# A change to a kernel

A Trainium2 kernel in Tile. Each change is traced through the code before it is run; then its result is given, and at the end why.

## The inputs

From the reference program:

~~~python
kernel_name = 'mk_decoder_postln_d2_seqx_r4_93d3ae'
~~~

The reference program's inputs, by name, type and shape:

~~~text
x: float32 [4, 512, 256]
ctx_1024: float32 [4, 512, 256]
mask_BxSxS2_bk1: bool [4, 512, 512]
L0_attn_fwd_in_proj_w: float32 [1024, 256]
L0_attn_fwd_conv_w: float32 [512, 4]
L0_attn_fwd_conv_b: float32 [512]
L0_attn_fwd_x_proj_w: float32 [48, 512]
L0_attn_fwd_dt_proj_w: float32 [512, 16]
L0_attn_fwd_dt_proj_b: float32 [512]
L0_attn_fwd_A_log: float32 [512, 16]
L0_attn_fwd_D: float32 [512]
L0_attn_fwd_out_proj_w: float32 [256, 512]
L0_attn_bwd_in_proj_w: float32 [1024, 256]
L0_attn_bwd_conv_w: float32 [512, 4]
L0_attn_bwd_conv_b: float32 [512]
L0_attn_bwd_x_proj_w: float32 [48, 512]
L0_attn_bwd_dt_proj_w: float32 [512, 16]
L0_attn_bwd_dt_proj_b: float32 [512]
L0_attn_bwd_A_log: float32 [512, 16]
L0_attn_bwd_D: float32 [512]
L0_attn_bwd_out_proj_w: float32 [256, 512]
L0_attn_ln_gamma: float32 [256]
L0_attn_ln_beta: float32 [256]
L0_xattn_w_q: float32 [16, 256, 64]
L0_xattn_w_k: float32 [16, 256, 64]
L0_xattn_w_v: float32 [16, 256, 64]
L0_xattn_w_o: float32 [1024, 256]
L0_xattn_b_o: float32 [256]
L0_xattn_gamma: float32 [256]
L0_xattn_beta: float32 [256]
L0_ffn_shared_up: float32 [1, 256, 1024]
L0_ffn_shared_down: float32 [1, 1024, 256]
L0_ffn_routed_up: float32 [8, 256, 1024]
L0_ffn_routed_down: float32 [8, 1024, 256]
L0_ffn_router_w: float32 [256, 8]
L1_attn_Wq: float32 [256, 256]
L1_attn_bq: float32 [256]
L1_attn_Wk: float32 [256, 256]
L1_attn_bk: float32 [256]
L1_attn_Wv: float32 [256, 256]
L1_attn_bv: float32 [256]
L1_attn_Wo: float32 [256, 256]
L1_attn_bo: float32 [256]
L1_attn_Wq_lsr: float32 [16, 16, 32]
L1_attn_Wk_lsr: float32 [16, 16, 32]
L1_xattn_W_Q: float32 [16, 256, 16]
L1_xattn_W_K: float32 [16, 256, 16]
L1_xattn_W_V: float32 [16, 256, 16]
L1_xattn_g_w: float32 [256, 256]
L1_xattn_g_b: float32 [256]
L1_xattn_out_w: float32 [256, 256]
L1_xattn_out_b: float32 [256]
L1_ffn_t_emb: float32 [4, 256]
L1_ffn_sw1: float32 [256, 512]
L1_ffn_sb1: float32 [512]
L1_ffn_sw3: float32 [256, 512]
L1_ffn_sb3: float32 [512]
L1_ffn_sw2: float32 [512, 256]
L1_ffn_sb2: float32 [256]
L1_ffn_w1: float32 [8, 256, 256]
L1_ffn_b1: float32 [8, 256]
L1_ffn_w2: float32 [8, 256, 256]
L1_ffn_b2: float32 [8, 256]
~~~

## The kernel

This version passes the check below. Parts that the changes do not touch are left out, as marked.

~~~python
from contextlib import ExitStack
import numpy as np
import concourse.bass as bass
import concourse.tile as tile
from concourse import mybir
from concourse._compat import with_exitstack
F32 = mybir.dt.float32
R32 = mybir.dt.float32r
U8 = mybir.dt.uint8
BF = mybir.dt.bfloat16
U32 = mybir.dt.uint32
I32 = mybir.dt.int32
# ... lines 13 to 16 left out
B, S, D = 4, 512, 256
NT = B * S
P = 128
TB = S // P
# ... lines 21 to 23 left out
NE = 8
# ... lines 25 to 52 left out
def layernorm4(nc, k, y, out, name):
    mv = k.small.tile([P, TB, 2], F32, name="ln_mv")
    for i in range(TB):
        st = k.small.tile([P, 6], F32, name="ln_st")
        nc.vector.bn_stats(st, y[:, i, :])
        nc.vector.bn_aggr(mv[:, i, :], st)
    r = rstd_of(nc, k.small, mv[:, :, 1], TB, k.nhalf, EPS, "ln", k)
    for i in range(TB):
        nc.vector.tensor_scalar(out[:, i, :], y[:, i, :], mv[:, i, 0:1], r[:, i : i + 1], ALU.subtract, ALU.mult)
def to_T(nc, k, x, name, pool, psum, tag, bufs=None, psum_bufs={}, tag_=None):
    xT = pool.tile([P, D // P, S], F32, name=name, tag=tag_ or name, bufs=bufs)
    for c in range(D // P):
        ps = psum.tile([P, S], F32, name=name + "_ps", tag=tag, **psum_bufs)
        for i in range(TB):
            nc.tensor.transpose(ps[:, i * P : (i + 1) * P], x[:, i, c * P : (c + 1) * P], k.ident)
        if c % 2:
            nc.scalar.copy(xT[:, c, :], ps)
# ... lines 70 to 89 left out
def mamba_pre(nc, tc, k, a, b, di, m, big, med, ps, dram):
# ... lines 91 to 94 left out
    src = a["xT"] if di == 0 else a["xTr"]
    nc.sync.dma_start(out=m.xT, in_=src[:, b, :].rearrange("(c p) t -> p c t", p=P))
# ... lines 97 to 119 left out
    nc.scalar.copy(dlb, pd)
# ... lines 121 to 127 left out
    nc.scalar.copy(m.C, pt)
# ... lines 129 to 146 left out
def mamba_scan(nc, tc, k, a, di, m, big, med, ps):
# ... lines 148 to 156 left out
    for n in range(NST + 1):
# ... lines 158 to 161 left out
        for c in range(4):
# ... lines 163 to 174 left out
            if len(late) > 1 or n == NST and c == 3:
                add(*late.pop(0))
# ... lines 177 to 223 left out
def softmax_rows(nc, k, sp, n, bias, scale, smp, small, name, z, bufs=3):
    sm = smp.tile([P, 512], F32, name=name + "_sm", bufs=bufs)
    mx = small.tile([P, 1], F32, name=name + "_mx")
    nc.vector.tensor_tensor_reduce(sm[:, 0:n], sp, bias, -scale, 3.0e38, ALU.add, ALU.min, accum_out=mx)
    nc.scalar.activation(sm[:, 0:n], sm[:, 0:n], AF.Exp, bias=mx, scale=-1.0, accum_out=z)
    return sm
# ... lines 230 to 233 left out
def xattn_keys(nc, k, a, kv, wp, med, ps):
    wk, wv = load_w(nc, wp, a["x_wk"], "x_wk"), load_w(nc, wp, a["x_wv"], "x_wv")
    for b in range(B):
        ctxT = med.tile([P, 2, S], F32, name="x_ctxT")
        nc.sync.dma_start(out=ctxT, in_=a["ctxT"][:, b, :].rearrange("(c p) t -> p c t", p=P))
        for c in range(8):
            pk = ps.tile([P, S], F32, name="x_pk", tag="kv")
# ... lines 241 to 243 left out
            nc.scalar.copy(hi, pk)
# ... lines 245 to 247 left out
            for n, t in enumerate((hi, lo)):
                nc.sync.dma_start(out=kv.k[n, b, c], in_=t.bitcast(F32))
        for i in range(TB):
            v = med.tile([P, 2, S], F32, name="x_vw")
            for c in range(2):
                pv = ps.tile([P, S], F32, name="x_pv", tag="kv")
                for kk in range(2):
                    nc.tensor.matmul(pv, lhsT=ctxT[:, kk, i * P : (i + 1) * P], rhs=wv[:, kk, c * S : (c + 1) * S], start=kk == 0, stop=kk == 1)
                nc.scalar.copy(v[:, c, :], pv)
                yield
            nc.sync.dma_start(out=kv.v[b, i], in_=v.rearrange("p c n -> p (c n)"))
def xattn(nc, tc, k, a, b, kv, xin, big, med, ps, xout):
# ... lines 260 to 264 left out
    cnt = k.small.tile([P, TB], F32, name="x_cnt")
# ... lines 266 to 275 left out
    def values(hg):
        v = big.tile([P, TB, D], F32, name="x_v", bufs=2)
        nc.sync.dma_start(out=v, in_=kv.v[b, :, :, hg * D : (hg + 1) * D].rearrange("i p n -> p i n"))
        return v
    def queries(pair, dst):
# ... lines 281 to 285 left out
        nc.scalar.copy(hi, pq)
# ... lines 287 to 298 left out
    def keys(pair):
        st = []
        for e in range(2):
            t = med.tile([P, S], R32, name="x_sk", bufs=4)
            for half in range(2):
                nc.sync.dma_start(out=t.bitcast(F32)[64 * half : 64 * half + 64, :], in_=kv.k[0, b, pair, 64 * e : 64 * e + 64, :])
            st.append(t)
        lo = med.tile([P, S], R32, name="x_kl", bufs=2)
        nc.sync.dma_start(out=lo.bitcast(F32), in_=kv.k[1, b, pair])
# ... lines 308 to 314 left out
    def settle(pair, z, pa, oT):
        h2 = pair % 2
        nc.vector.reciprocal(z, z)
        nc.vector.tensor_tensor(z, z, bc(cnt, 2, 2), ALU.add)
        kv.mark = z[0:1, 0, 0:1]
        zr = med.tile([P, TB, 2, 64], F32, name="x_zr")
        nc.scalar.copy(zr, z.unsqueeze(3).to_broadcast([P, TB, 2, 64]))
        pz = ps.tile([P, S], F32, name="x_pz", tag="xtp", bufs=2)
        for i in range(TB):
            nc.tensor.transpose(pz[:, i * P : (i + 1) * P], zr[:, i, :, :].rearrange("p h d -> p (h d)"), k.ident)
        zT = med.tile([P, S], F32, name="x_zT", tag="x_zr")
        nc.scalar.copy(zT, pz)
        yield
        nc.vector.tensor_tensor(oT[:, h2, :], pa, zT, ALU.mult)
        if h2:
            wo = wt["x_wo"]
            yield
            yield
            for j in range(2):
                po = ps.tile([P, 2, D], F32, name="x_po", tag="xtp", bufs=2)
                for i in range(2):
                    t0 = (2 * j + i) * P
                    for hh in range(2):
                        nc.tensor.matmul(po[:, i, :], lhsT=oT[:, hh, t0 : t0 + P], rhs=wo[:, hh, :], start=hh == 0, stop=hh == 1)
                nc.vector.tensor_tensor(cb[:, 2 * j : 2 * j + 2, :], po, cb[:, 2 * j : 2 * j + 2, :], ALU.add)
                yield
# ... lines 341 to 343 left out
    for pair in range(8):
# ... lines 345 to 352 left out
        pa = ps.tile([P, S], F32, name="x_pa", tag="xpa", bufs=1)
        z = k.small.tile([P, TB, 2], F32, name="x_z")
        ex, pts = {}, {}
        def score(i, e):
            sp = ps.tile([P, S], F32, name="x_sp", tag="xps", bufs=2)
            r = slice(64 * e, 64 * e + 64)
            qs = cur["q"][e][:, i * P : (i + 1) * P]
            nc.tensor.matmul(sp, lhsT=qs, rhs=cur["k"][e], start=True, stop=False)
            nc.tensor.matmul(sp, lhsT=qs[r, :], rhs=cur["kl"][r, :], start=False, stop=True)
            ex[i, e] = softmax_rows(nc, k, sp, S, mb[:, i, :], 0.125, med, k.small, "x", z[:, i, e : e + 1])
        def turn(i, e):
            tp = ps.tile([P, TB, P], F32, name="x_tp", tag="xtp", bufs=2)
            for j in range(TB):
                nc.tensor.transpose(tp[:, j, :], ex[i, e][:, j * P : (j + 1) * P], k.ident)
            pts[i, e] = med.tile([P, TB, P], F32, name="x_pT", bufs=4)
            nc.scalar.copy(pts[i, e], tp)
        def mix(i):
            for j in range(TB):
                for e in range(2):
                    c0 = h2 * P + e * 64
                    nc.tensor.matmul(pa[e * 64 : e * 64 + 64, i * P : (i + 1) * P], lhsT=v[:, j, c0 : c0 + 64], rhs=pts[i, e][:, j, :], start=j == 0, stop=j == TB - 1, tile_position=(0, e * 64), skip_group_check=True)
        for i in range(TB + 2):
            for e in range(2):
                if i < TB:
                    score(i, e)
                if 1 <= i <= TB:
                    turn(i - 1, e)
# ... lines 380 to 388 left out
            if i >= 2:
                mix(i - 2)
        pend = settle(pair, z, pa, oT)
# ... lines 392 to 395 left out
    mv = k.small.tile([P, TB, 2], F32, name="ln_mv")
    for i in range(TB):
        st = k.small.tile([P, 6], F32, name="ln_st")
        nc.vector.bn_stats(st, cb[:, i, :])
        nc.vector.bn_aggr(mv[:, i, :], st)
    sd = k.small.tile([P, TB], F32, name="x_sd")
    nc.gpsimd.tensor_scalar(sd, mv[:, :, 1], float(D) / (D - 1), None, ALU.mult)
    s2 = k.small.tile([P, TB], F32, name="x_s2")
# ... lines 404 to 406 left out
    z = cb if xout is None else xout
# ... lines 408 to 413 left out
    kv.out = z
def route(nc, k, lg, keep, pool, ps):
# ... lines 416 to 448 left out
    end = pool.tile([P, NE], F32, name="rt_end")
    nc.vector.tensor_tensor_scan(end, k.ones[:, 0:NE], nt, 0.0, ALU.mult, ALU.add)
    st = pool.tile([P, NE], F32, name="rt_st")
    nc.vector.tensor_tensor(st, end, nt, ALU.subtract)
# ... lines 453 to 464 left out
    nc.vector.tensor_tensor(te, bc(end, NTILE, 1), bc(k.iota8[:, 0:NTILE], NE, 2), ALU.is_le)
# ... lines 466 to 471 left out
def ffn_start(nc, k, a, m, wp, shp, xs, x2d):
# ... lines 473 to 476 left out
    m.sup = shp.tile([P, 2, 1024], F32, name="f_sup", tag="w0")
    m.sdn = shp.tile([P, 8, D], F32, name="f_sdn", tag="w1")
def ffn_up(nc, a, m, e, mark):
    t, n = ((m.sup, a["f_sup"]), (m.sdn, a["f_sdn"]))[e] if e < 2 else (m.wu[:, e - 2, :, :], a["f_rup"][e - 2])
    nc.gpsimd.tensor_copy(t[0:1, 0, 0:1], mark)
    nc.sync.dma_start(out=t, in_=n.rearrange("(c p) n -> p c n", p=P))
def ffn(nc, tc, k, a, accd, xs, xrt, yrt, m, wp, keep, med, ps):
# ... lines 484 to 493 left out
    for b in range(B):
        xT = to_T(nc, k, xs[b], "f_xT", med, ps, "fpt", bufs=4, tag_="f_hr")
        pg = ps.tile([P, TB, NE], F32, name="f_pg", tag="fpd")
        for i in range(TB):
            for kk in range(2):
                nc.tensor.matmul(pg[:, i, :], lhsT=xT[:, kk, i * P : (i + 1) * P], rhs=wr[:, kk, :], start=kk == 0, stop=kk == 1)
        nc.vector.tensor_copy(lg[:, b * TB : (b + 1) * TB, :], pg)
# ... lines 501 to 519 left out
    sc = []
    for j in range(NTB):
        for s in range(2):
            g = nc.gpsimd.indirect_dma_start(out=xrt, out_offset=bass.IndirectOffsetOnAxis(ap=m.slot[:, s, j : j + 1], axis=0), in_=xs[j // TB][:, j % TB, :], in_offset=None)
            for o in sc:
                tc.declare_no_dep(g.ins, o, reason="slots are distinct")
            sc.append(g.ins)
# ... lines 527 to 553 left out
    def turn(h):
        hT = med.tile([P, 8, P], F32, name="f_hT", bufs=2)
        for f in range(2):
            ph = ps.tile([P, TB, P], F32, name="f_ph", tag="fht", bufs=2)
            for c in range(4):
                nc.tensor.transpose(ph[:, c, :], h[:, f, c * P : (c + 1) * P], k.ident)
            if f:
                nc.scalar.copy(hT[:, 4 * f : 4 * f + 4, :], ph)
            else:
                nc.vector.tensor_copy(hT[:, 4 * f : 4 * f + 4, :], ph)
        return hT
# ... lines 565 to 574 left out
    for j in range(NTILE):
        hT = turn(h)
# ... lines 577 to 584 left out
def ffn_gather(nc, k, m, accd, yrt, xs, pool):
    for b in range(B):
# ... lines 587 to 615 left out
def attn_weights(nc, k, pool, a):
    w = pool.tile([P, 4, 2, D], F32, name="a_w", tag="w0")
    for i, n in enumerate("qkvo"):
        nc.sync.dma_start(out=w[:, i, :, :], in_=a["a_w" + n].rearrange("(c p) n -> p c n", p=P))
        setattr(k, "a_w" + n, w[:, i, :, :])
    r = pool.tile([P, 1540], F32, name="a_r", tag="w1")
    k.lsr = [r[:, 512 * i : 512 * i + 512].rearrange("p (c n) -> p c n", c=4) for i in range(2)]
    k.a_bv, k.a_bo = r[:, 1024:1280], r[:, 1280:1536]
    k.a_bq, k.a_bk = r[:, 1536:1538], r[:, 1538:1540]
    nc.gpsimd.memset(r[:, 0:1024], 0.0)
    for t, n in zip(k.lsr, ("a_lq", "a_lk")):
        for h in range(NH):
            c, i = h // 8 * 2 + h % 2, h % 8 // 2
            nc.sync.dma_start(out=t[(h % 8) * 16 : (h % 8) * 16 + 16, c, i * 32 : i * 32 + 32], in_=a[n][h])
    for t, n in ((k.a_bv, "a_bv"), (k.a_bo, "a_bo")):
        nc.scalar.dma_start(out=t, in_=a[n].partition_broadcast(P))
    for t, n in ((k.a_bq, "a_bq"), (k.a_bk, "a_bk")):
        nc.sync.dma_start(out=t, in_=a[n].rearrange("(c p) -> p c", p=P))
# ... lines 634 to 647 left out
    k.w2 = pool.tile([P, 8, 2, D], F32, name="g_w2")
    nc.sync.dma_start(out=k.w2, in_=a["g_w2"].rearrange("e (c p) n -> p e c n", p=P))
    nc.vector.tensor_scalar(k.w2, k.w2, 0.25, None, ALU.mult)
    k.gb1 = pool.tile([P, 8, 2], F32, name="g_gb1")
    nc.sync.dma_start(out=k.gb1, in_=a["g_b1"].rearrange("e (c p) -> p e c", p=P))
    k.bias2 = pool.tile([P, 8, D], F32, name="g_bias2")
def glu_bias(nc, k, pool, a):
    b2 = pool.tile([P, 8, D], F32, name="g_b2", bufs=1)
    nc.scalar.dma_start(out=b2, in_=a["g_b2"].partition_broadcast(P))
    for r in range(8):
        ea, eb = (3 * r) % 8, (3 * r + 7) % 8
        nc.gpsimd.tensor_tensor(k.bias2[:, r, :], b2[:, ea, :], b2[:, eb, :], ALU.add)
    nc.vector.tensor_scalar(k.g_b2s, k.g_b2s, 2.0, None, ALU.mult)
    nc.gpsimd.tensor_tensor(k.bias2, k.bias2, bc(k.g_b2s, 8, 1), ALU.add)
    nc.vector.tensor_scalar(k.bias2, k.bias2, 0.25, None, ALU.mult)
def fill_vpad(nc, vp, i, src, bias):
    sv = src.rearrange("p (g e d) -> p g e d", g=8, e=2)
    for e in range(2):
        dst = vp[:, i, :, e, e * 16 : e * 16 + 16]
        if bias is None:
            nc.scalar.copy(dst, sv[:, :, e, :])
        else:
            bv = bias.rearrange("p (g e d) -> p g e d", g=8, e=2)
            nc.vector.tensor_tensor(dst, sv[:, :, e, :], bv[:, :, e, :], ALU.add)
def l1_project(nc, tc, k, x, m, med, ps, dram):
    m.xT = to_T(nc, k, x, "a_xT", med, ps, m.tag, bufs=1)
    yield
    m.d = []
    qTs = []
    for wt, bt, nm in ((k.a_wq, k.a_bq, "q"), (k.a_wk, k.a_bk, "k")):
        qT = med.tile([P, 2, S], F32, name="a_T" + nm, bufs=1)
        qTs.append(qT)
        for c in range(2):
            pq = ps.tile([P, S], F32, name="a_pq", tag=m.tag)
            for kk in range(2):
                nc.tensor.matmul(pq, lhsT=wt[:, kk, c * P : (c + 1) * P], rhs=m.xT[:, kk, :], start=kk == 0, stop=kk == 1)
            nc.scalar.activation(qT[:, c, :], pq, AF.Identity, bias=bt[:, c : c + 1])
            yield
        m.d.append(dram.tile([2, NH, 32, S], F32, name="a_d" + nm))
    for c in range(4):
        for side in range(2):
            pq = ps.tile([P, S], F32, name="a_pq", tag=m.tag)
            nc.tensor.matmul(pq, lhsT=k.lsr[side][:, c, :], rhs=qTs[side][:, c // 2, :], start=True, stop=True)
            hi = med.tile([P, S], R32, name="a_hi", bufs=2)
            nc.scalar.copy(hi, pq)
            lo = med.tile([P, S], R32, name="a_lo", bufs=2)
            nc.vector.tensor_tensor(lo, pq, hi.bitcast(F32), ALU.subtract)
            for n, t in enumerate((hi, lo)):
                nc.sync.dma_start(out=m.d[side][n, 4 * c : 4 * c + 4, :, :].rearrange("r p t -> (r p) t"), in_=t.bitcast(F32))
            yield
def l1_stacks(nc, m, c4, big):
    st = []
    for side, parts in enumerate(((0, 1, 0), (0, 0, 1))):
        t = big.tile([96, 4, S], R32, name="a_s" + "qk"[side], bufs=3)
        for n, part in enumerate(parts):
            nc.sync.dma_start(out=t.bitcast(F32)[32 * n : 32 * n + 32, :, :], in_=m.d[side][part, 4 * c4 : 4 * c4 + 4, :, :].rearrange("r p t -> p r t"))
        st.append(t)
    return st
def l1_values(nc, k, m, ps):
    for j in range(2):
        pv = ps.tile([P, 2, D], F32, name="a_pv", tag=m.tag)
        for i in range(2):
            t0 = (2 * j + i) * P
            for kk in range(2):
                nc.tensor.matmul(pv[:, i, :], lhsT=m.xT[:, kk, t0 : t0 + P], rhs=k.a_wv[:, kk, :], start=kk == 0, stop=kk == 1)
            fill_vpad(nc, m.v, 2 * j + i, pv[:, i, :], k.a_bv)
        yield
def l1_out(nc, k, m, x, ps):
    nc.gpsimd.tensor_tensor(x, x, bc(k.a_bo, TB, 1), ALU.add)
    yield
    for j in range(2):
        two = slice(2 * j, 2 * j + 2)
        po = ps.tile([P, 2, D], F32, name="a_po", tag="pre")
        for i in range(2):
            t0 = (2 * j + i) * P
            for c in range(2):
                nc.tensor.matmul(po[:, i, :], lhsT=m.oT[:, c, t0 : t0 + P], rhs=k.a_wo[:, c, :], start=c == 0, stop=c == 1)
        nc.vector.tensor_tensor(x[:, two, :], po, x[:, two, :], ALU.add)
        yield
    layernorm4(nc, k, x, x, "a_ln")
# ... lines 728 to 752 stand in the diff
        else:
            nc.scalar.copy(pts[r][:, o : o + i + 1, :], tp[:, 0 : i + 1, :])
    def mix(m, c4, i):
        e = c4 % 2
        for j in range(i + 1):
            for r in range(4):
                nc.tensor.matmul(m.pa[32 * r : 32 * r + 32, i * P : (i + 1) * P], lhsT=m.v[:, j, c4 // 2 * 4 + r, e, :], rhs=pts[r][:, i * (i + 1) // 2 + j, :], start=e == 0 and i == 0, stop=e == 1 and i == TB - 1 and j == i, tile_position=(0, 32 * r), skip_group_check=True)
    def settle(m, c8):
        zs = k.small.tile([P, TB, 8], F32, name="a_zs", bufs=2)
        nc.vector.reciprocal(zs, m.z[:, :, c8 * 8 : c8 * 8 + 8])
        zr = med.tile([P, TB, 8, 16], F32, name="a_zr", bufs=1)
        nc.gpsimd.tensor_copy(zr, zs.unsqueeze(3).to_broadcast([P, TB, 8, 16]))
        pz = ps.tile([P, S], F32, name="a_pz", tag="pre")
        for i in range(TB):
            nc.tensor.transpose(pz[:, i * P : (i + 1) * P], zr[:, i, :, :].rearrange("p h d -> p (h d)"), k.ident)
# ... lines 768 to 785 stand in the diff
    nc.vector.tensor_tensor(dst[:, two, :], pp, ct[:, two, :], ALU.mult)
    rt = med.tile([P, 2, D], F32, name="r_rt", bufs=2)
    sw = lambda t: t.rearrange("p i (a t) -> p (i a) t", t=2)
    nc.vector.tensor_tensor(sw(rt), sw(pp)[:, :, ::-1], sw(st[:, two, :]), ALU.mult)
    nc.gpsimd.tensor_tensor(dst[:, two, :], dst[:, two, :], rt, ALU.add)
def ret_proj(nc, ps, src, wt, ip):
    pp = ps.tile([P, 2, D], F32, name="r_pp", tag="rp")
    for i in range(2):
        t0 = (2 * ip + i) * P
        for kk in range(2):
            nc.tensor.matmul(pp[:, i, :], lhsT=src[:, kk, t0 : t0 + P], rhs=wt[:, kk, :], start=kk == 0, stop=kk == 1)
    return pp
def ret_ctx(nc, tc, k, a, b, m, big, med, ps):
    ctxT = med.tile([P, 2, S], F32, name="r_ctxT", bufs=1)
    nc.sync.dma_start(out=ctxT, in_=a["ctxT"][:, b, :].rearrange("(c p) t -> p c t", p=P))
    m.vp = k.r_vpad[b % 2]
    v = big.tile([P, TB, D], F32, name="r_v", bufs=1)
    kx = big.tile([P, TB, D], F32, name="r_kx", bufs=1)
    for ip in range(2):
        pv = ret_proj(nc, ps, ctxT, k.r_wv, ip)
        nc.scalar.copy(v[:, 2 * ip : 2 * ip + 2, :], pv)
        for i in range(2):
            fill_vpad(nc, m.vp, 2 * ip + i, pv[:, i, :], None)
        yield
        rotate(nc, k, med, ret_proj(nc, ps, ctxT, k.r_wk, ip), k.cosk, k.sink, ip, kx)
        yield
    m.kE = big.tile([P, 2, 2, S], F32, name="r_kE", bufs=2)
    m.sb = big.tile([P, 2, TB - 1, P], F32, name="r_sb", bufs=2)
    for c in range(2):
        pt = ps.tile([P, S], F32, name="r_pt", tag="rp")
        for i in range(TB):
            nc.tensor.transpose(pt[:, i * P : (i + 1) * P], kx[:, i, c * P : (c + 1) * P], k.ident)
        nc.scalar.activation(m.kE[:, c, 0, :], pt, AF.Copy, scale=k.eo[:, 0:1])
        nc.scalar.activation(m.kE[:, c, 1, :], pt, AF.Copy, scale=k.eo[:, 1:2])
        yield
        pst = ps.tile([P, TB - 1, P], F32, name="r_pst", tag="rp")
        for i in range(TB - 1):
            nc.tensor.matmul(pst[:, i, :], lhsT=kx[:, i, c * P : (c + 1) * P], rhs=v[:, i, c * P : (c + 1) * P], start=True, stop=True)
        nc.vector.tensor_tensor(m.sb[:, c, :, :], pst, bc(k.bdm, TB - 1, 1), ALU.mult)
        for i in range(1, TB - 1):
            nc.gpsimd.tensor_tensor(m.sb[:, c, i, :], m.sb[:, c, i, :], m.sb[:, c, i - 1, :], ALU.add)
        yield
def ret_query(nc, tc, k, x, m, big, med, ps):
    xT = to_T(nc, k, x, "r_xT", med, ps, "rp", bufs=1)
    yield
    qx = big.tile([P, TB, D], F32, name="r_qx", bufs=1)
    m.gate = big.tile([P, TB, D], F32, name="r_gate", bufs=2)
    for ip in range(2):
        rotate(nc, k, med, ret_proj(nc, ps, xT, k.r_wq, ip), k.cosq, k.sinq, ip, qx)
        yield
        pg = ret_proj(nc, ps, xT, k.r_gw, ip)
        gl = med.tile([P, 2, D], F32, name="r_gl", bufs=1)
        nc.vector.tensor_tensor(gl, pg, bc(k.r_gb, 2, 1), ALU.add)
        th = med.tile([P, 2, D], F32, name="r_th", bufs=1)
        nc.scalar.activation(th, gl, AF.Tanh, scale=0.5)
        nc.vector.scalar_tensor_tensor(m.gate[:, 2 * ip : 2 * ip + 2, :], th, 1.0, gl, ALU.add, ALU.mult)
        yield
    m.qT = big.tile([P, 2, S], F32, name="r_qT", bufs=2)
    for c in range(2):
        pt = ps.tile([P, S], F32, name="r_pt", tag="rp")
        for i in range(TB):
            nc.tensor.transpose(pt[:, i * P : (i + 1) * P], qx[:, i, c * P : (c + 1) * P], k.ident)
        nc.scalar.copy(m.qT[:, c, :], pt)
        yield
def ret_norm(nc, k, x, m, ret, ip, med, ps):
    pn = ps.tile([P, 2, D], F32, name="r_pn", tag="rp")
    for i in range(2):
        for c in range(2):
            nc.tensor.transpose(pn[:, i, c * P : (c + 1) * P], ret[:, c, i * P : (i + 1) * P], k.ident)
    g = lambda t: t.rearrange("p i (h d) -> p (i h) d", d=16)
    mu = k.small.tile([P, 2 * NH], F32, name="r_mu", bufs=2)
    nc.vector.tensor_reduce(mu, g(pn), AX.X, ALU.add)
    nc.vector.tensor_scalar(mu, mu, 1.0 / 16, None, ALU.mult)
    xm = med.tile([P, 2, D], F32, name="r_xm", bufs=2)
    nc.vector.tensor_tensor(g(xm), g(pn), bc(mu, 16, 2), ALU.subtract)
    sq = med.tile([P, 2, D], F32, name="r_sq", bufs=1)
    nc.scalar.activation(sq, xm, AF.Square)
    yield
    va = k.small.tile([P, 2 * NH], F32, name="r_va", bufs=2)
    nc.vector.tensor_reduce(va, g(sq), AX.X, ALU.add)
    nc.gpsimd.tensor_scalar(va, va, 4.0 / 16, 4.0 * EPS, ALU.mult, ALU.add)
    rs = k.small.tile([P, 2 * NH], F32, name="r_rs", bufs=2)
# ... lines 868 to 877 left out
    nc.scalar.copy(yT, pt)
# ... lines 879 to 885 left out
def ret_mix(nc, tc, k, x, m, big, med, ps):
    nc.gpsimd.tensor_tensor(x, x, bc(k.r_ob, TB, 1), ALU.add)
    cells = [(ip, c, g) for ip in range(2) for c in range(2) for g in range(4)]
    norms = []
    sm, pr, ret = {}, {}, {}
    for t in range(len(cells) + 1):
        if t < len(cells):
            ip, c, g = cells[t]
            q = slice(32 * g, 32 * g + 32)
            ss = ps.tile([P, 2, 2, P], F32, name="r_ss", tag="ss")
            for i in range(2):
                t0 = (2 * ip + i) * P
                for e in range(2):
                    nc.tensor.matmul(ss[:, i, e, :], lhsT=m.kE[q, c, e, t0 : t0 + P], rhs=m.qT[q, c, t0 : t0 + P], start=True, stop=True, tile_position=(32 * g, 0))
# ... lines 900 to 902 left out
        if t > 0:
            ip, c, g = cells[t - 1]
            if g == 0:
                pr = ps.tile([P, 2 * P], F32, name="r_pr", tag="pr")
                for n, i in enumerate(i for i in (2 * ip, 2 * ip + 1) if i > 0):
                    o = (i % 2) * P
                    nc.tensor.matmul(pr[:, o : o + P], lhsT=m.sb[:, c, i - 1, :], rhs=m.qT[:, c, i * P : (i + 1) * P], start=n == 0, stop=False, skip_group_check=True)
            for e in range(2):
                for i in range(2):
                    nc.tensor.matmul(pr[32 * g : 32 * g + 32, i * P : (i + 1) * P], lhsT=m.vp[:, 2 * ip + i, c * 4 + g, e, :], rhs=sm[t - 1][:, i, e, :], start=False, stop=e == 1 and i == 1, tile_position=(0, 32 * g), skip_group_check=True)
            if g == 3:
                if c == 0:
                    ret = med.tile([P, 2, 2 * P], F32, name="r_ret", bufs=2)
                nc.scalar.copy(ret[:, c, :], pr)
# ... lines 917 to 925 left out
def l1_ffn(nc, tc, k, b2, xTb, big, med, ps, out):
    N2 = 2 * S
    hs = big.tile([P, 4, N2], F32, name="g_hs", bufs=1)
    for bb in range(2):
        sl = slice(bb * S, bb * S + S)
        for c in range(4):
            p1 = ps.tile([P, S], F32, name="g_p1", tag="aps")
            p3 = ps.tile([P, S], F32, name="g_p3", tag="aps")
            for pp, wt in ((p1, k.g_s1), (p3, k.g_s3)):
                for kk in range(2):
                    nc.tensor.matmul(pp, lhsT=wt[:, kk, c * P : (c + 1) * P], rhs=xTb[:, kk, sl], start=kk == 0, stop=kk == 1)
            ah = med.tile([P, S], F32, name="g_ah")
            nc.scalar.activation(ah, p1, AF.Identity, scale=0.5, bias=k.g_b1h[:, c : c + 1])
            th = med.tile([P, S], F32, name="g_th")
            nc.scalar.activation(th, ah, AF.Tanh)
            nc.vector.scalar_tensor_tensor(ah, th, 1.0, ah, ALU.add, ALU.mult)
            nc.vector.scalar_tensor_tensor(hs[:, c, sl], p3, k.g_b3s[:, c : c + 1], ah, ALU.add, ALU.mult)
    outv = out.rearrange("(g i r) d -> g r i d", g=2, r=8)
    for r in range(8):
        xr = [xTb[:, kk, r::8] for kk in range(2)]
        hr = []
        for e in ((3 * r) % 8, (3 * r + 7) % 8):
            pe = ps.tile([P, 2, P], F32, name="g_pe", tag="aps")
            hh = med.tile([P, 2, P], F32, name="g_hh", bufs=4)
            for f in range(2):
                for kk in range(2):
                    nc.tensor.matmul(pe[:, f, :], lhsT=k.w1[:, e, kk, f * P : (f + 1) * P], rhs=xr[kk], start=kk == 0, stop=kk == 1)
                nc.scalar.activation(hh[:, f, :], pe[:, f, :], AF.Gelu, bias=k.gb1[:, e, f : f + 1])
            hr.append((e, hh))
        py = ps.tile([P, D], F32, name="g_py", tag="aps")
        for c in range(4):
            nc.tensor.matmul(py, lhsT=hs[:, c, r::8], rhs=k.g_s2[:, c, :], start=c == 0, stop=False)
        for kk in range(2):
            nc.tensor.matmul(py[:, kk * P : (kk + 1) * P], lhsT=xr[kk], rhs=k.ident, start=False, stop=False)
        for n, (e, hh) in enumerate(hr):
            for f in range(2):
                nc.tensor.matmul(py, lhsT=hh[:, f, :], rhs=k.w2[:, e, f, :], start=False, stop=n == 1 and f == 1)
        y = med.tile([P, D], F32, name="g_y")
        nc.vector.tensor_tensor(y, py, k.bias2[:, r, :], ALU.add)
        st = k.small.tile([P, 6], F32, name="g_st")
        nc.vector.bn_stats(st, y)
        mv = k.small.tile([P, 2], F32, name="g_mv")
        nc.vector.bn_aggr(mv, st)
        rs = rstd_of(nc, k.small, mv[:, 1:2], 1, k.nhalf, EPS, "g", k)
        nc.vector.tensor_scalar(y, y, mv[:, 0:1], rs, ALU.subtract, ALU.mult)
        nc.sync.dma_start(out=outv[b2, r], in_=y)
@with_exitstack
def body(ctx, tc, a, stage=6, src=None, frm=0):
    nc = tc.nc
    k = K()
    const = ctx.enter_context(tc.tile_pool(name="const", bufs=1))
    for n in ("ident", "rev"):
        t = const.tile([P, P], F32, name="c_" + n)
        nc.sync.dma_start(out=t, in_=a["c_" + n])
        setattr(k, n, t)
    k.nhalf = const.tile([P, 2 * NH], F32, name="nhalf")
    nc.gpsimd.memset(k.nhalf, -0.5)
    k.phalf = const.tile([P, NH], F32, name="phalf")
    nc.gpsimd.memset(k.phalf, 0.5)
    k.ln_g = load_row(nc, const, a["ln_g"], D, "ln_g")
    k.ln_b = load_row(nc, const, a["ln_b"], D, "ln_b")
    dram1 = ctx.enter_context(tc.tile_pool(name="dram1", bufs=1, space=bass.MemoryType.DRAM))
    x2d = dram1.tile([NT, D], F32, name="x2d")
    rows = lambda t, b: t[b * S : (b + 1) * S, :].rearrange("(i p) d -> p i d", p=P)
    outf = a["out"].rearrange("b s d -> (b s) d")
    def drive(g, n):
        for _ in range(n):
            if next(g, False) is False:
                return
    def opener(stack, prefix):
        def pool(name, bufs=1, **kw):
            if kw.get("space") != bass.MemoryType.DRAM:
                kw["reuse_waits"] = "tile"
            return stack.enter_context(tc.tile_pool(name=prefix + name, bufs=bufs, **kw))
        return pool
    end = lambda: iter(())
    def finish(xs):
        for b in range(B):
            nc.sync.dma_start(out=rows(outf, b), in_=xs[b])
    cu, ca = ExitStack(), ExitStack()
    with ExitStack() as c1:
        pool = lambda name, bufs, **kw: c1.enter_context(tc.tile_pool(name=name, bufs=bufs, **kw))
        k.small = pool("small0", 8)
# ... lines 1009 to 1014 stand in the diff
        mstack = ExitStack()
        mpool = opener(mstack, "m")
        right = dict(side="right")
        mwp, mbig, mmed = mpool("w", **right), mpool("big", **right), mpool("med", **right)
        mps = mpool("ps", space=PSUM, **right)
        kstack = ExitStack()
        kpool = opener(kstack, "k")
        kg = xattn_keys(nc, k, a, kv, kpool("w"), kpool("med", 2), kpool("ps", 3, space=PSUM))
        x1, ms = {}, {}
        def pre(it):
            ms[it] = K()
            return mamba_pre(nc, tc, k, a, it // 2, it % 2, ms[it], mbig, mmed, mps, dram)
        def attend(b):
            yield from xattn(nc, tc, k, a, b, kv, x1[b], x.big, x.med, x.ps, xa[b] if b == B - 1 and stage > 2 else None)
            x2 = kv.out
            if b < B - 1 or stage <= 2:
                nc.gpsimd.dma_start(out=rows(outf if stage == 2 else x2d, b), in_=x2)
            yield
        if src is None:
            g0 = pre(0)
            next(g0)
            mamba_weights(nc, tc, k, mwp, a)
            drive(g0, 99)
        else:
            x2d = src
        xs_, out = [], end()
        def step(n):
            while n and xs_:
                if next(xs_[0], False) is False:
                    xs_.pop(0)
                else:
                    n -= 1
        last = 2 * B - 1
        def close(it):
            yield from mamba_out(nc, tc, k, a, it % 2, ms[it], mmed, mps)
            if it % 2:
                b = it // 2
                x1[b] = x.med.tile([P, TB, D], F32, name="x1", bufs=2)
                mamba_post(nc, tc, k, a, b, ms[it - 1].yo, ms[it].yo, mmed, mps, x1[b])
                if stage == 1:
                    nc.sync.dma_start(out=rows(outf, b), in_=x1[b])
                else:
                    xs_.append(attend(b))
            yield
        x = K()
        for it in range(2 * B if src is None else 0):
            nx = pre(it + 1) if it < last else end()
            for n, c in mamba_scan(nc, tc, k, a, it % 2, ms[it], mbig, mmed, mps):
                if c == 0:
                    drive(out, 1)
                if c == 2 and n >= 4:
                    drive(nx, 1)
                if it < 2:
                    drive(kg, 1 if c % 2 else 0)
                elif c != 1:
                    step(1)
            if it == 1:
                drive(kg, 999)
                kstack.close()
                xpool = opener(c1, "x")
                x.big, x.med = xpool("big"), xpool("med")
                x.ps = xpool("ps", space=PSUM)
# ... lines 1077 to 1082 stand in the diff
        small = opener(ctx, "l")("small", 4, side="right")
        shp = opener(ca, "a")("w", side="right")
        fm = K()
# ... lines 1086 to 1092 stand in the diff
            step(1)
            if e < NE + 2 and kv.mark is not old:
                for _ in range(2 if e else 3):
                    if e < NE + 2:
                        ffn_up(nc, a, fm, e, kv.mark)
                        e += 1
                old = kv.mark
    if stage <= 2:
        cu.close()
        return
    if frm >= 3:
        for b in range(B):
            nc.sync.dma_start(out=xa[b], in_=rows(src, b))
    def shared_psum(pool, bufs):
        ps = pool("ps", space=PSUM)
        p = K()
        p.tile = lambda s, d, name, tag: ps.tile(s, d, name=name, tag=tag, bufs=bufs[tag])
        return p
    k.small = small
    xrt = dram1.tile([NTILE * P, D], F32, name="xrt")
    yrt = dram1.tile([NTILE * P, D], F32, name="yrt")
    accd = dram1.tile([NT, D], F32, name="accd")
    keep = opener(ctx, "f")("keep")
    gg = end()
    with ExitStack() as cf:
        if frm < 3:
# ... lines 1119 to 1125 stand in the diff
    ret_weights(nc, k, rpool("w"), a)
    with ExitStack() as c:
        pool = opener(c, "a")
        big, med, adram = pool("big"), pool("med"), pool("dram", 2, space=bass.MemoryType.DRAM)
        psa = shared_psum(pool, {"pre": 2, "asp": 3, "atp": 2, "apa": 1})
        if frm < 3:
            gg = ffn_gather(nc, k, fm, accd, yrt, xa, med)
        if stage == 3:
            drive(gg, 99)
        vpad = make_vpad(nc, pool("v"), "a_vpad", 2)
        st, ms = {}, [K() for _ in range(B)]
        for b in range(B):
            ms[b].v, ms[b].tag = vpad[b % 2], "pre" if b else "asp"
        def project(b):
            if b < B:
                yield from l1_project(nc, tc, k, xa[b], ms[b], med, psa, adram)
                yield from l1_values(nc, k, ms[b], psa)
        def stacks(g):
            if g < 4 * B:
                st[g] = l1_stacks(nc, ms[g // 4], g % 4, big)
        set_consts(nc, k, big, a, (("cmask", S),))
        if frm < 4 and stage > 3:
            drive(gg, 5)
# ... lines 1149 to 1159 stand in the diff
                if q % 2:
                    drive(og, 1)
                else:
                    drive(pg, 1)
                if q % 16 == 1:
                    stacks(n // 16 + 2)
            drive(l1_out(nc, k, ms[B - 1], xa[B - 1], psa), 99)
    ca.close()
    if stage in (3, 4):
        cr.close()
        return finish(xa)
    cg = ExitStack()
    gpool = opener(cg, "g")
    gw = gpool("w", side="right")
    with ExitStack() as c:
        pool = opener(c, "r")
        big, med = pool("big"), pool("med", 2)
        psr = shared_psum(pool, {"rp": 3, "ss": 3, "pr": 2})
        k.r_vpad = make_vpad(nc, pool("v"), "r_vpad", 2)
        ms = [K() for _ in range(B)]
        def lead(b):
            yield from ret_ctx(nc, tc, k, a, b, ms[b], big, med, psr)
            yield from ret_query(nc, tc, k, xa[b], ms[b], big, med, psr)
        if frm < 5:
            drive(lead(0), 99)
        for b in range(B if frm < 5 else 0):
            nx = lead(b + 1) if b + 1 < B else end()
            for _ in ret_mix(nc, tc, k, xa[b], ms[b], big, med, psr):
                drive(nx, 1)
            drive(nx, 99)
            if b == 0:
                glu_weights(nc, k, gw, a)
    cr.close()
    if stage == 5:
        cg.close()
        return finish(xa)
    with cg:
        big, med = gpool("big"), gpool("med", 2)
        psg = shared_psum(gpool, {"aps": 8})
        glu_bias(nc, k, med, a)
        for b2 in range(2):
            xTb = big.tile([P, 2, 2 * S], F32, name="g_xTb", bufs=1)
            for bb in range(2):
                for c in range(2):
                    pt = psg.tile([P, S], F32, name="g_pt", tag="aps")
                    for i in range(TB):
                        nc.tensor.transpose(pt[:, i * P : (i + 1) * P], xa[2 * b2 + bb][:, i, c * P : (c + 1) * P], k.ident)
                    nc.scalar.copy(xTb[:, c, bb * S : bb * S + S], pt)
            l1_ffn(nc, tc, k, b2, xTb, big, med, psg, outf)
def constants():
    c = {}
    c["upper"] = np.triu(np.ones((P, P), np.float32), 1)
    c["ones"] = np.ones((P, P), np.float32)
    full = lambda v: np.ascontiguousarray(np.broadcast_to(np.asarray(v, np.float32), (P, len(v))))
    c["iota8"] = full(np.arange(NTILE))
    c["iota128"] = full(P * np.arange(NTB))
    c["seg"] = full((np.arange(P) % NTB != 0).astype(np.float32))
    c["ident"] = np.eye(P, dtype=np.float32)
    c["rev"] = np.ascontiguousarray(np.eye(P, dtype=np.float32)[::-1])
    i = np.arange(P)
    c["tri"] = (i[:, None] <= i[None, :]).astype(np.float32)
    c["bdm"] = (i[:, None] // 16 == i[None, :] // 16).astype(np.float32)
    c["eo"] = np.stack([(i // 16) % 2 == 0, (i // 16) % 2 == 1], 1).astype(np.float32)
    cm = np.zeros((P, S), np.float32)
    cm[:, S - P :] = np.where(i[None, :] > i[:, None], np.float32(BIG), np.float32(0))
    c["cmask"] = cm
    hd = D // NH
    base = (np.arange(0, hd, 2, dtype=np.float64) + 0.4 * hd) / (1.4 * hd)
    power = np.arange(-(S // 2), S - S // 2, dtype=np.float64)[:, None] / 512.0
    scale = base[None, :] ** power
    freq = 1.0 / 10000.0 ** (np.arange(hd // 2, dtype=np.float64) / (hd // 2))
    ang = np.arange(S, dtype=np.float64)[:, None] * freq[None, :]
    gam = 1.0 - np.exp(np.linspace(np.log(1.0 / 32.0), np.log(1.0 / 512.0), NH))
    dec = gam[None, :] ** np.arange(S, dtype=np.float64)[:, None]
    sgn = np.tile([-1.0, 1.0], hd // 2)
    for nm, sc, dc in (("q", scale, dec), ("k", 1.0 / scale, 1.0 / dec)):
        co = np.repeat(np.cos(ang) * sc, 2, axis=1)
        si = np.repeat(np.sin(ang) * sc, 2, axis=1) * sgn
        c["cos" + nm] = (co[:, None, :] * dc[:, :, None]).reshape(S, D).astype(np.float32)
        c["sin" + nm] = (si[:, None, :] * dc[:, :, None]).reshape(S, D).astype(np.float32)
    return {"c_" + n: v for n, v in c.items()}
def layout(i):
    T = lambda v: np.transpose(np.asarray(v))
    f = lambda n: np.asarray(i[n])
    x, ctx = f("x"), f("ctx_1024")
    d = {
        "x": x,
        "xT": np.transpose(x, (2, 0, 1)),
        "xTr": np.transpose(x[:, ::-1, :], (2, 0, 1)),
        "ctx": ctx,
        "ctxT": np.transpose(ctx, (2, 0, 1)),
# ... lines 1251 to 1264 left out
    heads = lambda v: np.transpose(np.asarray(v), (1, 0, 2)).reshape(D, -1)
# ... lines 1266 to 1285 left out
    return {n: np.ascontiguousarray(v) for n, v in d.items()}
def kernel(**inputs):
# ... lines 1288 to 1294 left out
    a["out"] = nc.dram_tensor("out_0_dram", (B, S, D), F32, kind="ExternalOutput").ap()
# ... lines 1296 to 1299 left out
~~~

## The check

Each version is built for the chip and then run in the instruction-level simulator with its race detector on. The run must end, and the outputs must be finite and agree with the reference within bounds. A version can fail by a data race, a semaphore race, a deadlock, NaN or inf, wrong values, a read of memory that it has not written, or a refusal by the build. The simulator fills memory that was never written with NaN and refuses most reads of bytes that still belong to an earlier tile. Tile gives a tile its slot at its first write; tiles of one tag take their slots in the order in which the code first writes them, while other ready work may be reordered; a deadlock over slots is found when the kernel is built.

## Change 1, to the kernel above

~~~diff
--- before.py
+++ after.py
@@ -728,25 +728,31 @@
     yield
 def l1_heads(nc, tc, k, ms, st, big, med, ps, LAG=2):
     cells = [(b, c4, r, i) for b in range(B) for c4 in range(4) for r in range(4) for i in range(TB)]
-    ex, pts = {}, {}
+    sc, ex, tps, pts = {}, {}, {}, {}
     def score(b, c4, r, i):
         m = ms[b]
         if c4 == r == i == 0:
             m.z = k.small.tile([P, TB, NH], F32, name="a_z", bufs=2)
             m.oT = big.tile([P, 2, S], F32, name="a_oT", bufs=2)
-        h = c4 // 2 * 8 + 2 * r + c4 % 2
         n = (i + 1) * P
         sp = ps.tile([P, S], F32, name="a_sp", tag="asp")
         sq, sk = st[4 * b + c4]
         nc.tensor.matmul(sp[:, 0:n], lhsT=sq[:, r, i * P : (i + 1) * P], rhs=sk[:, r, 0:n], start=True, stop=True)
-        ex[b, c4, r, i] = softmax_rows(nc, k, sp[:, 0:n], n, k.cmask[:, S - n : S], 1.0 / np.sqrt(32.0).item(), med, k.small, "a", m.z[:, i, h : h + 1], bufs=6)
+        sc[b, c4, r, i] = sp
+    def weigh(b, c4, r, i):
+        h = c4 // 2 * 8 + 2 * r + c4 % 2
+        n = (i + 1) * P
+        ex[b, c4, r, i] = softmax_rows(nc, k, sc.pop((b, c4, r, i))[:, 0:n], n, k.cmask[:, S - n : S], 1.0 / np.sqrt(32.0).item(), med, k.small, "a", ms[b].z[:, i, h : h + 1], bufs=6)
     def turn(b, c4, r, i):
-        if i == 0:
-            pts[r] = med.tile([P, 10, P], F32, name="a_pT", bufs=5)
         tp = ps.tile([P, TB, P], F32, name="a_tp", tag="atp")
         e = ex.pop((b, c4, r, i))
         for j in range(i + 1):
             nc.tensor.transpose(tp[:, j, :], e[:, j * P : (j + 1) * P], k.ident)
+        tps[b, c4, r, i] = tp
+    def settle_turn(b, c4, r, i):
+        if i == 0:
+            pts[r] = med.tile([P, 10, P], F32, name="a_pT", bufs=5)
+        tp = tps.pop((b, c4, r, i))
         o = i * (i + 1) // 2
         if i % 2:
             nc.vector.tensor_copy(pts[r][:, o : o + i + 1, :], tp[:, 0 : i + 1, :])
@@ -768,18 +774,24 @@
         zT = med.tile([P, S], F32, name="a_zT", bufs=1)
         nc.scalar.copy(zT, pz)
         nc.vector.tensor_tensor(m.oT[:, c8, :], m.pa, zT, ALU.mult)
-    for t in range(len(cells) + LAG):
-        if t < len(cells):
-            score(*cells[t])
-        if t >= LAG:
-            b, c4, r, i = cells[t - LAG]
-            turn(b, c4, r, i)
-            if r == 3:
-                if c4 % 2 == 0 and i == 0:
-                    ms[b].pa = ps.tile([P, S], F32, name="a_pa", tag="apa")
-                mix(ms[b], c4, i)
-                if c4 % 2 and i == TB - 1:
-                    settle(ms[b], c4 // 2)
+    D0, D1, D2, D3 = LAG
+    for t in range(len(cells) + D3):
+        at = lambda d: cells[t - d] if 0 <= t - d < len(cells) else None
+        if at(0):
+            score(*at(0))
+        if at(D0):
+            weigh(*at(D0))
+        if at(D1):
+            turn(*at(D1))
+        if at(D2):
+            settle_turn(*at(D2))
+        if at(D3) and at(D3)[2] == 3:
+            b, c4, r, i = at(D3)
+            if c4 % 2 == 0 and i == 0:
+                ms[b].pa = ps.tile([P, S], F32, name="a_pa", tag="apa")
+            mix(ms[b], c4, i)
+            if c4 % 2 and i == TB - 1:
+                settle(ms[b], c4 // 2)
         yield t
 def rotate(nc, k, med, pp, ct, st, ip, dst):
     two = slice(2 * ip, 2 * ip + 2)
@@ -1009,6 +1021,7 @@
         wp = pool("w0", 1)
         dram = pool("dram", 2, space=bass.MemoryType.DRAM)
         kv = K()
+        kv.mark = None
         kv.k = dram1.tile([2, B, 8, P, S], F32, name="kvk")
         kv.v = dram1.tile([B, TB, P, 1024], F32, name="kvv")
         xattn_weights(nc, k, wp, a)
@@ -1077,6 +1090,7 @@
             drive(nx, 99)
             out = close(it)
         drive(out, 99)
+        kstack.close()
         mstack.close()
         xp = ctx.enter_context(tc.tile_pool(name="xp", bufs=1, side="right", reuse_waits="tile"))
         xa = [xp.tile([P, TB, D], F32, name=f"xa{b}") for b in range(B)]
@@ -1086,7 +1100,7 @@
         ffn_start(nc, k, a, fm, opener(cu, "f")("up", side="right"), shp, xa, x2d)
         while len(xs_) > 1:
             step(1)
-        for b in range(B - 1):
+        for b in range(B - 1 if src is None else 0):
             nc.gpsimd.dma_start(out=xa[b], in_=rows(x2d, b))
         old, e = kv.mark, 0
         while xs_:
@@ -1119,7 +1133,7 @@
             fpool = opener(cf, "f")
             fg = ffn(nc, tc, k, a, accd, xa, xrt, yrt, fm, fpool("down"), keep, fpool("med"), fpool("ps", 2, space=PSUM))
             drive(fg, 99)
-            attn_weights(nc, k, shp, a)
+        attn_weights(nc, k, shp, a)
     cu.close()
     cr = ExitStack()
     rpool = opener(cr, "r")
@@ -1149,11 +1163,11 @@
             drive(project(0), 99)
             stacks(0)
             stacks(1)
-            pg, og, LAG = end(), end(), 2
+            pg, og, LAG = end(), end(), (0, 3, 4, 5)
             for n in l1_heads(nc, tc, k, ms, st, big, med, psa, LAG):
                 b, q = divmod(n, 64)
                 drive(gg, 1 if n % 2 else 0)
-                if q == LAG and b > 0:
+                if q == LAG[3] and b > 0:
                     og = l1_out(nc, k, ms[b - 1], xa[b - 1], psa)
                 if q == 12:
                     pg = project(b + 1)
~~~

### Trace

1. The hunks in order.
- Hunk 1 (`l1_heads`): `score` keeps only the matmul into `a_sp` (PSUM tag `asp`, 3 slots) and parks it in `sc`. New `weigh` runs `softmax_rows` (`a_sm`, bufs 6; `m.z`). `turn` keeps the transposes into `a_tp` (tag `atp`, 2 slots). New `settle_turn` allocates `pts[r]` (`a_pT`, bufs 5) and copies `tp` out.
- Hunk 2: the loop runs stages at lags D0..D3 and `len(cells) + D3` trips; `mix`, `a_pa` (tag `apa`, 1 slot) and `settle` move to lag D3.
- Hunk 3: `kv.mark = None`.
- Hunk 4: a further `kstack.close()`.
- Hunk 5: the reload of `xa[b]` depends on `src is None`.
- Hunk 6: `attn_weights` leaves `if frm < 3`.
- Hunk 7: `LAG = (0, 3, 4, 5)`; `l1_out` starts at `q == LAG[3]`.

2. Cell numbering. There are 256 cells, index 64b + 16c4 + 4r + i. Trip t runs score(t), weigh(t), turn(t-3), settle_turn(t-4), mix(t-5), in that order. The loop has 261 trips; the last, t=260, handles cell 255 = (3,3,3,3), so the final `mix` and `settle` are reached. The lambda `at` is rebuilt and used inside one trip, so its `t` is current. `cells[...]` is a non-empty tuple, truthy even for (0,0,0,0).

3. Tag `asp`. With D0=0, `sc.pop` follows `sc[...] = sp` in the same trip. One `a_sp` is open in code order, as before. `m.z` is created in `score` of cell 64b before `ms[b].z` is read in `weigh` of that cell. The head index `h` is the same formula, moved.

4. `a_sm`, 6 slots. Cell t is written in trip t and last read by the transposes in trip t+3. At trip t the tiles of cells t-3..t are open: 4 of 6. Fits.

5. Tag `atp`, 2 slots. `turn(t-3)` writes a new `tp` before `settle_turn(t-4)` reads the previous one. Trip 3 writes tp(0); trip 4 writes tp(1), then copies tp(0); trip 5 writes tp(2), needing the slot of tp(0), whose copy stands in trip 4. Two open of two; each new tile waits only on a reader earlier in the code. The last copy, cell 255, comes at trip 259.

6. Does `mix` read the right `pts[r]`? `mix` looks up `pts[r]` at the time it is traced, for r = 0..3, and `settle_turn` replaces `pts[r]` when `i == 0`. Before the change, `mix` followed `turn` of the same cell, so no replacement could come between. Now `mix` is one cell behind `settle_turn` (D3 - D2 = 1), and `settle_turn` comes first in the trip. Group 0 (b=0, c4=0), cells 12..15 have r=3:
- Trip 16: settle_turn(12) allocates `pts[3]`, block 0. mix(11) has r=2, skipped.
- Trip 17: settle_turn(13), mix i=0 reads block 0 of `pts[0..3]`. All written.
- Trip 18: settle_turn(14), mix i=1 reads blocks 1, 2. Written.
- Trip 19: settle_turn(15), mix i=2 reads blocks 3..5. Written.
- Trip 20: settle_turn(16). Cell 16 = (0,1,0,0), `i == 0`, so `pts[0] = med.tile([P, 10, P], ..., name="a_pT", bufs=5)` names a new tile, and `o = 0` writes only `pts[0][:, 0:1, :]`. Then mix for cell 15, i=3, runs `rhs=pts[r][:, i * (i + 1) // 2 + j, :]`, blocks 6..9.

For r=0 those blocks belong to the new tile, which has only block 0 written. Blocks 6..9 of it are copied at settle_turn(19), trip 23, after the read.

7. What do those bytes hold? The new tile is the fifth of its tag and takes the fifth slot at its first write in trip 20. The first matmul of mix i=3 (j=0, r=0) reads block 6, bytes 3072..3583 of each partition of that tile. They were never written under this tile: either NaN fill or bytes of an earlier tile, since the pools of earlier phases (`cf`, `c1`) have closed and SBUF is reused. The simulator refuses most reads of an earlier tile's bytes. The same pattern repeats at trips 36, 52, ... up to 244; at trip 36 the new `pts[0]` sits in a reused `a_pT` slot, so blocks 6..9 still belong to an earlier `a_pT` tile. Only the last group is clean, since cell 256 does not exist. The fault lies in Python name binding, so no schedule avoids it.

8. Slots of `a_pT`. The old `pts[0]` has its last reader in trip 19. At most 4 or 5 tiles are open against 5 slots, and every release precedes the allocation in code, so the build finds no cycle here.

9. PSUM flags in `mix`. The `start` and `stop` expressions are unchanged and the matmuls keep their order among themselves. The new `a_pa` at cell 44 (trip 49) follows `settle` of cell 31 (trip 36), so one `apa` slot suffices.

10. `l1_out` timing. `settle(ms[b-1], 1)` runs for cell 64b-1 at trip 64b+4; `og` is created at q=5 and, q being odd, driven at once. `m.oT` is complete in code order by then. The remaining yields fall at q=7, 9, 11, all before the next `og`. For n=256..260, b=4 and q only reaches 4, so `l1_out` of batch 3 runs once, after the loop. `a_z` and `a_oT` with 2 slots: batch b's are allocated at trip 64b, batch b-2's readers finished long before. Tag `pre` tiles are each consumed close to their write, with `l1_out` done at q=11 or earlier than `project` at q=12 needs both slots.

11. `stacks(n // 16 + 2)` fires at `q % 16 == 1`; for n=257 it asks for g=18, refused by `g < 4 * B`. The stacks are read only by `score` at lag 0, unchanged.

12. Hunks 3 to 6. `kv.mark` is overwritten in `settle` of `xattn` long before `old, e = kv.mark, 0`. A second `close()` on an emptied `ExitStack` has no callbacks left. With the defaults `src=None`, `frm=0` the reload loop keeps its B-1 trips, and `attn_weights` runs at the same place, still inside `with ExitStack() as cf`. The call of `body` in `kernel` is left out.

13. Weighing. One fault is found, certain on every schedule: from trip 20 on, `mix` with i=3 reads blocks 6..9 of a freshly allocated `pts[0]` before any write to them. The build should succeed, as no slot cycle appears. In the run, the first such matmul reads bytes not written under that tile; a refusal of the read is the expected first failure. The forecast is a read of unwritten or stale memory.

Verdict before the run: it reads memory that it has not written, or goes out of bounds (chance of passing: 3 in 100).

### Result

The version read memory that it had not written, or went out of bounds.

~~~text
RuntimeError: Attempt to read data for sbuf tensor a_pT_17690 (id: 3064) accessed memory that's potentially conflicting with
  - f_wu_12537 (line 476, id: 2344)
~~~

## Trying a fix

Step 6 of the trace found this read, and step 7 the stale bytes: a_pT_17690 (id 3064) is a rebound pts[0] with only block 0 written, and f_wu_12537 (id 2344, line 476) is the earlier tile beneath. The delayed mix must be traced before settle_turn rebinds the name.

~~~diff
--- before.py
+++ after.py
@@ -784,6 +784,4 @@
         if at(D1):
             turn(*at(D1))
-        if at(D2):
-            settle_turn(*at(D2))
         if at(D3) and at(D3)[2] == 3:
             b, c4, r, i = at(D3)
@@ -793,4 +791,6 @@
             if c4 % 2 and i == TB - 1:
                 settle(ms[b], c4 // 2)
+        if at(D2):
+            settle_turn(*at(D2))
         yield t
 def rotate(nc, k, med, pp, ct, st, ip, dst):
~~~

At trip 20, mix(15) now reads the old pts[0] before settle_turn(16) replaces it; every cell that mix reads was copied by the previous trip. All four lags stay. Tag atp still has at most two open tiles, a_pT fits its five slots, and a_pa is settled before its next allocation. The other parked dictionaries use full cell keys. The remaining risk is a later fault hidden by this early stop, likely small. Chance of passing: 90 in 100.

The patched version passed the check.

The run confirms that the read is gone, that no second fault lay behind it and that the build finds no slot cycle. The patched version was not run on a chip. The patch cures the fault and keeps all four lags; it gives up only the place of the `settle_turn` copies, now traced after `mix` and `settle`. The cause's "must be traced before" is too strong: by the code, keying `pts` by `(b, c4, r)` in `settle_turn` and `mix` would also do (not run).

## Why change 1 failed

The rule comes from the code: a Python dict entry is looked up when the reading line is traced, so the last read through a key must be traced before that key is bound to a new tile. In the original kernel `mix` followed `turn` of the same cell, so no rebinding came between.

By the code, a chip would be harmed too (not run): partitions 0..31, columns 384..511 of `m.pa` would take products of stale bytes in 15 of 16 groups.

The trace in hindsight. Step 6 decided it by running trips 16 to 20 across the group boundary.

The message settles the doubt of step 7: the bytes still belonged to an earlier tile, and the read was refused. That owner is not an `a_pT` tile, which points to a slot in first use and so likely to trip 20, not trip 36. Step 7 guessed at the closed pools `cf` and `c1`; the owner is likely from the pool under `cu`, its allocation being left out. Step 12 rested on the left-out call of `body`. The failing run got past the build, as steps 8 and 13 expected. In the patched version the last read of the old `pts[0]` moves from trip 19 of step 8 to trip 20, and the five slots still suffice.

To carry over. When a change puts a lag between the stage that allocates a tile into a Python dict and the stage that reads it, run the trips across a group boundary and check that the key is not rebound to a new tile before the last read of the old one is traced.
